# A change to a kernel

A Trainium2 kernel in raw Bass. Each change is traced through the code before it is run; then its result is given, and at the end why.

## The inputs

From the reference program:

~~~python
kernel_name = 'mk_flamingo_gated_d1_seqx_r4_e6a9f2'
~~~

The reference program's inputs, by name, type and shape:

~~~text
x: float32 [4, 512, 256]
ctx_1024: float32 [4, 1024, 256]
g_xattn: float32 [1]
g_ffn: float32 [1]
L0_xattn_cos: float32 [1024, 32]
L0_xattn_sin: float32 [1024, 32]
L0_xattn_ln_lat_g: float32 [256]
L0_xattn_ln_lat_b: float32 [256]
L0_xattn_ln_ctx_g: float32 [256]
L0_xattn_ln_ctx_b: float32 [256]
L0_xattn_Wq: float32 [256, 1024]
L0_xattn_Wkv: float32 [256, 2048]
L0_xattn_Wo: float32 [1024, 256]
L0_xattn_bo: float32 [256]
L0_ffn_w1: float32 [4, 256, 1024]
L0_ffn_b1: float32 [4, 1024]
L0_ffn_w2: float32 [4, 1024, 256]
L0_ffn_b2: float32 [4, 256]
L0_ffn_wr: float32 [256, 4]
L0_ffn_br: float32 [4]
~~~

## The kernel

This version passes the check below. Parts that the changes do not touch are left out, as marked.

~~~python
from contextlib import ExitStack
import concourse.bass as bass
from concourse import mybir
ALU = mybir.AluOpType
ACT = mybir.ActivationFunctionType
F32 = mybir.dt.float32
F32R = mybir.dt.float32r
EPS = 1e-5
CLIP = 11.0
EXP_LOW, EXP_HIGH = 1.6701700790245659e-05, 59874.14171519782
def flamingo_kernel(nc, x, ctx_in, g_xattn, g_ffn, cos, sin, lat_g, lat_b, ctx_g, ctx_b, w_q, w_kv, w_o, b_o,
                    w_1, b_1, w_2, b_2, w_r, b_r, out):
    P = 128
    B, N, D = x.shape
    S = ctx_in.shape[1]
    INNER = w_q.shape[1]
    HALF = cos.shape[1]
    DH = 2 * HALF
    E, _, HID = w_1.shape
    KT = D // P
    UNITS = INNER // (4 * DH)
    UW = 4 * DH
    ST = S // P
    NT = N // P
    CH = 4
    STEPS = 2 * CH
    BS = UNITS * STEPS
    PAIRS = 2 * UNITS
    MT = HID // P
    EARLY = (B - 1) * NT
    TS = 256
    SLOT_TILES = (2 * EARLY * P) // TS + E - 1
    JOBS = SLOT_TILES + E
    assert (P, KT, ST, NT, STEPS, DH, N) == (128, 2, 8, 4, ST, 64, 512)
    with ExitStack() as stack:
        def sb(name, shape, dt=F32):
            return stack.enter_context(nc.sbuf_tensor(name, [P] + shape, dt))
        def ps(name, width):
            return stack.enter_context(nc.psum_tensor(name, [P, width], F32))
        def sem(name):
            return stack.enter_context(nc.semaphore(name))
# ... lines 42 to 61 left out
        acc = sb("acc", [2, 2 * N])
        xacc = sb("xacc", [B * NT, D])
        k_raw = sb("k_raw", [UW])
        rot_c = sb("rot_c", [UW])
# ... lines 66 to 144 left out
        xs_d = nc.dram_tensor("slots_x", [SLOT_TILES * TS, D], F32)
        ys_d = nc.dram_tensor("slots_y", [SLOT_TILES * TS, D], F32)
# ... lines 147 to 170 left out
        l_st = sem("l_st")
# ... lines 172 to 206 left out
        wo_mm = sem("wo_mm")
        wo_out = sem("wo_out")
# ... lines 209 to 264 left out
        def step_no(b, u, s):
            return b * BS + (u * STEPS + s)
        def tile_no(b, t):
            return b * ST + t
        def kv_no(b, u, t):
            return b * BS + (u * ST + t)
        def pair_no(b, p):
            return b * PAIRS + p
        QH = N // 2
        TURN = BS - ST - 6
        NORM, SCALE, LOAD = TURN - 1, TURN - 2, TURN - 4
        L_TURN = TURN + ST
        L_AGG, L_NORM = SCALE - NT - 1, SCALE
        def wait(eng, semaphore, count):
            if not (isinstance(count, int) and count <= 0):
                eng.wait_ge(semaphore, count)
        def k_part(u, t, part):
            return kst[:, u % 2, :, part, t * P:(t + 1) * P]
        HALVES = 2 * B
        EH = EARLY // 2
        R_NORM, R_TURN = STEPS + 1, STEPS + 2
        R_RANK = R_TURN + EH + 1
        LATE_TILE = 4
        PIECE = 2
        PIECES = 4
        def piece_raw(piece):
            return wraw[:, (piece % 2) * 1024:(piece % 2 + 1) * 1024]
        def piece_of(piece, part):
            at = (piece // 2) * 4096 + part * 2048 + (piece % 2) * 1024
            return big[0][:, at:at + 1024]
        def x_row(j):
            return (rows, more)[j // 4 % 2][:, j % 4, :]
        def y_row(n):
            if n < 8:
                return x_row(n)
            if n < 16:
                return acc[:, (n - 8) // 4, (n - 8) % 4 * D:((n - 8) % 4 + 1) * D]
            if n < 20:
                return lat_r[:, n - 16, :]
            return (w_raw[:, n - 20, :] if n < 22 else l_aff[:, n - 22, :])
        def raw_of(job, half):
            store = wraw if job % 2 else pall
            return store[:, half * 2048:(half + 1) * 2048]
        def w_of(job, half, part):
            at = half * 4096 + part * 2048
            return big[job % 2][:, at:at + 2048]
        def attention(eng, before, step):
            before()
            for s in range(STEPS):
                step(0, 0, s, False)
            with eng.Fori(0, B - 1) as b:
                for u in range(1, UNITS + 1):
                    for s in range(STEPS):
                        step(b + u // UNITS, u % UNITS, s, False)
            for u in range(1, UNITS):
                for s in range(STEPS):
                    step(B - 1, u, s, True)
        SLOTS = ST + 3
        def is_first(b, u):
            return isinstance(b, int) and b == 0 and u == 0
        def next_unit(b, u):
            return (b, u + 1) if u + 1 < UNITS else (b + 1, 0)
        def next_pair(b, p):
            return (b, p + 1) if p + 1 < PAIRS else (b + 1, 0)
        block = stack.enter_context(nc.Block())
        @block.sync
        def _(sp):
            def bcast(v):
                return v.rearrange("(a n) -> a n", a=1).to_broadcast([P, v.shape[0]])
            def load_ctx(b, t):
                wait(sp, c_tr, tile_no(b, t) - 3)
                src = ctx_in[b] if isinstance(b, int) else ctx_in[bass.ds(b, 1)].rearrange("a s d -> (a s) d")
                sp.dma_start(rows[:, t % 4, :], src[t * P:(t + 1) * P, :]).then_inc(ld_ctx[t % 4], 16)
            def load_wq(b, u):
                if isinstance(b, int) and b * UNITS + u == 1:
                    sp.wait_ge(wq_ready, 1)
                wait(sp, wo_ready, b * UNITS + u - 1)
                sp.dma_start(w_raw[:], w_q[:, u * UW:(u + 1) * UW].rearrange("(k p) n -> p k n", p=P)).then_inc(ld_wq, 16)
            def load_wo(b, u, last):
                if last and u == UNITS - 1:
                    sp.wait_ge(wo_ready, b * UNITS + u)
                else:
# ... lines 347 to 352 left out
            def load_wkv(u):
                for k in range(KT):
                    sp.dma_start(wkv_raw[:, u, k], w_kv[k * P:(k + 1) * P, :].rearrange("p (w n) -> p w n", w=2)
                                 [:, :, u * UW:(u + 1) * UW]).then_inc(ld_w[u], 16)
            def before():
                load_ctx(0, 0)
                load_ctx(0, 1)
                load_wkv(0)
                load_ctx(0, 2)
                sp.dma_start(cosb[:], cos.rearrange("(t p) c -> p t c", p=P)).then_inc(ld_rope, 16)
                sp.dma_start(sinb[:, :, 1, :], sin.rearrange("(t p) c -> p t c", p=P)).then_inc(ld_rope, 16)
                load_ctx(0, 3)
                sp.dma_start(xacc[:, 0:NT, :], x[0].rearrange("(a p) d -> p a d", p=P)).then_inc(ld_x[0], 16)
                load_wq(0, 0)
                for u in range(1, UNITS):
                    load_wkv(u)
                    load_ctx(0, 3 + u)
                for t in range(3 + UNITS, ST):
                    load_ctx(0, t)
                sp.dma_start(gates2[:, 0:1], bcast(g_xattn)).then_inc(ld_small, 16)
                sp.dma_start(gates2[:, 1:2], bcast(g_ffn)).then_inc(ld_small, 16)
                sp.dma_start(bo_b[:], bcast(b_o)).then_inc(ld_bo, 16)
                sp.dma_start(brb[:], bcast(b_r)).then_inc(ld_small, 16)
                with nc.allow_non_contiguous_dma(reason="small vectors of the experts"):
                    sp.dma_start(b1t[:], b_1.rearrange("e (m p) -> p (e m)", p=P)).then_inc(ld_small, 16)
                    sp.dma_start(wrt[:], w_r.rearrange("(k p) e -> p k e", p=P)).then_inc(ld_small, 16)
                for t in range(1, B):
                    sp.dma_start(xacc[:, t * NT:(t + 1) * NT, :], x[t].rearrange("(a p) d -> p a d", p=P)).then_inc(ld_x[1], 16)
            def step(b, u, s, last):
                if s == 0:
                    nb, nu = next_unit(b, u)
                    if not (last and u == UNITS - 1):
                        load_wq(nb, nu)
                if s == 4:
                    load_wo(b, u, last)
                i = u * STEPS + s
                if not last and 0 <= i - LOAD < ST:
                    load_ctx(b + 1, i - LOAD)
                if last and i == STEPS:
                    sp.wait_ge(zeroed, 1)
                    sp.dma_start(xs_d[:].rearrange("(t p) d -> p t d", p=P),
                                 zeros.unsqueeze(1).to_broadcast([P, SLOT_TILES * TS // P, D])).then_inc(slots_clear, 16)
                if last and u == UNITS - 1:
                    if s == 1:
                        sp.wait_ge(r_owned, 1)
                        expert[0] = sp.value_load(owner[0:1, 0:1], min_val=0, max_val=E - 1)
                    for piece, at in enumerate((1, 1, 4, 5)):
                        if s == at:
                            load_piece(piece, expert[0])
                    if s == 5:
                        load_slots(0)
                        load_slots(1)
            expert = [None]
            def load_piece(piece, e):
                sp.wait_ge(pv_done, (B - 1) * BS + BS - STEPS)
                wait(sp, p_ready, piece - 1)
                k = (1, 4)[piece // 2]
                src = (w_1, w_2)[piece // 2][bass.ds(e, 1)].rearrange("b (a k p) n -> a p (b k) n", a=2, p=P)
                sp.dma_start(piece_raw(piece).rearrange("p (k n) -> p k n", k=k), src[piece % 2]).then_inc(ld_p[piece % 2], 16)
            def load_slots(k):
                for i in range(3):
                    sp.wait_ge(scattered[i], 16 * 8)
                wait(sp, s_tr, k - 1)
                sp.dma_start(x_slots[:, k % 2], xs_d[k * TS:(k + 1) * TS, :].rearrange("(i p) d -> p i d", p=P)
                             ).then_inc(ld_slot[k % 2], 16)
            def load_weights(job):
                if job < SLOT_TILES:
                    e = sp.value_load(owner[0:1, job:job + 1], min_val=0, max_val=E - 1)
                    views = (w_1[bass.ds(e, 1)].rearrange("b (k p) n -> p (b k) n", p=P),
                             w_2[bass.ds(e, 1)].rearrange("b (m p) n -> p (b m) n", p=P))
                else:
                    e = job - SLOT_TILES
                    views = (w_1[e].rearrange("(k p) n -> p k n", p=P), w_2[e].rearrange("(m p) n -> p m n", p=P))
                for half in range(2):
                    if job == 1 and half == 0:
                        sp.wait_ge(p_ready, PIECES)
                    elif job < 3:
                        sp.wait_ge(den_ready if job == 2 else pv_done, B * (PAIRS if job == 2 else BS))
                    else:
                        sp.wait_ge(w_ready[half], job - 2)
                    sp.dma_start(raw_of(job, half).rearrange("p (k n) -> p k n", k=views[half].shape[1]),
                                 views[half]).then_inc(f_ldw[job % 2][half], 16)
            def store_slots(k):
                sp.wait_ge(y_copied, k + 1)
                sp.dma_start(ys_d[k * TS:(k + 1) * TS, :].rearrange("(i p) d -> p i d", p=P),
                             y_st[:, k % 2, :].rearrange("p (i d) -> p i d", i=2)).then_inc(y_stored[k % 2], 16)
            attention(sp, before, step)
            load_weights(1)
            load_weights(2)
            sp.wait_ge(den_ready, B * PAIRS)
            sp.dma_start(b2b, b_2.rearrange("(a e) n -> a e n", a=1).to_broadcast([P, E, D])).then_inc(ld_b2, 16)
            for k in range(SLOT_TILES):
                if k:
                    store_slots(k - 1)
                    load_weights(k + 2)
                if k + 2 < SLOT_TILES:
                    load_slots(k + 2)
            store_slots(SLOT_TILES - 1)
            load_weights(JOBS - 2)
            load_weights(JOBS - 1)
            for t in range(B - 1):
                sp.wait_ge(fin, t + 1)
                sp.dma_start(out[t].rearrange("(a p) d -> p a d", p=P), xacc[:, t * NT:(t + 1) * NT, :]).then_inc(stored, 16)
            for i in range(NT):
                sp.wait_ge(y_out, (E - 1) * NT + i + 1)
                sp.dma_start(out[B - 1][i * P:(i + 1) * P, :], xacc[:, EARLY + i, :]).then_inc(stored, 16)
            sp.wait_ge(stored, 16 * (B - 1 + NT))
        @block.gpsimd
        def _(pool):
            g = nc.gpsimd
            def ctx_scale(b, t):
                pool.wait_ge(c_ag, tile_no(b, t) + 1)
                g.tensor_tensor(c_rs[:, t % 4, 0:1], c_mv[:, t % 4, 1:2], eps[:, 0:1], ALU.add).then_inc(c_e1, 1)
                pool.wait_ge(c_e1, tile_no(b, t) + 1)
                g.tensor_tensor(c_rs[:, t % 4, 1:2], c_rs[:, t % 4, 0:1], mhalf[:, 0:1], ALU.pow).then_inc(c_rstd, 1)
            def lat_scale(b):
                pool.wait_ge(l_ag, b * NT + NT)
                v = l_mv[:, :, 1]
                e1, r, w, e2 = (l_rs[:, i, :] for i in range(4))
                n = [b * 6]
                def chain(ins):
                    n[0] = n[0] + 1
                    ins.then_inc(l_ch, 1)
                    pool.wait_ge(l_ch, n[0])
                chain(g.tensor_tensor(e1, v, eps[:, 0:NT], ALU.add))
                chain(g.tensor_tensor(r, e1, mhalf[:, 0:NT], ALU.pow))
# ... lines 479 to 483 left out
            def wq_low(b, u):
                pool.wait_ge(wq_high, b * UNITS + u + 1)
                g.tensor_tensor(wq[:, 1], w_raw[:], wq[:, 0].bitcast(F32), ALU.subtract).then_inc(wq_ready, 1)
            def wo_low(b, u):
                pool.wait_ge(wo_high, b * UNITS + u + 1)
                g.tensor_tensor(wo[:, 1], w_raw[:], wo[:, 0].bitcast(F32), ALU.subtract).then_inc(wo_ready, 1)
            def rotate(b, u, t):
                n = kv_no(b, u, t)
                kh = k_raw[:].rearrange("p (h a c) -> p h a c", h=4, a=2)
                pool.wait_ge(kraw_out, n + 1)
                g.tensor_tensor(rot_s[:].rearrange("p (h a c) -> p h a c", h=4, a=2), kh[:, :, ::-1, :],
                                sinb[:, t].unsqueeze(1).to_broadcast([P, 4, 2, HALF]), ALU.mult).then_inc(rot2, 1)
                pool.wait_ge(rot1, n + 1)
                pool.wait_ge(rot2, n + 1)
                g.tensor_tensor(k_rot[:], rot_c[:], rot_s[:], ALU.add).then_inc(rot, 1)
            def rows_scale(lo, hi):
                pool.wait_ge(f_kept, hi // NT)
                n = hi - lo
                g.tensor_tensor(f_rs[:, 0, lo:hi], f_mv[:, lo:hi, 1], eps[:, 0:1].to_broadcast([P, n]), ALU.add).then_inc(f_eps, 1)
                pool.wait_ge(f_eps, 1 if lo == 0 else 2)
                g.tensor_tensor(f_rs[:, 1, lo:hi], f_rs[:, 0, lo:hi], mhalf[:, 0:1].to_broadcast([P, n]),
                                ALU.pow).then_inc(f_rstd, 1)
            def piece_low(piece):
                pool.wait_ge(p_high, piece + 1)
                g.tensor_tensor(piece_of(piece, 1), piece_raw(piece), piece_of(piece, 0).bitcast(F32),
                                ALU.subtract).then_inc(p_ready, 1)
            def scatter(n):
                j, r = (n // 2 + 4) % EARLY, n % 2
                if n == 0:
                    pool.wait_ge(r_routed, 1)
                    pool.wait_ge(slots_clear, 16)
                    pool.wait_ge(f_norm, EARLY)
                if n == 16:
                    pool.wait_ge(f_again, 4)
                g.indirect_dma_start(xs_d[:], bass.IndirectOffsetOnAxis(ap=route[:, r, j:j + 1], axis=0),
                                     x_row(j) if n < 16 else more[:, j, :], None,
                                     bounds_check=SLOT_TILES * TS - 1, oob_is_err=False).then_inc(scattered[n // 8], 16)
            def gather(n):
                if n == 0:
                    pool.wait_ge(y_stored[0], 16 * ((SLOT_TILES + 1) // 2))
                    pool.wait_ge(y_stored[1], 16 * (SLOT_TILES // 2))
                    pool.wait_ge(h_mm, SLOT_TILES * MT)
                j, r = n // 2, n % 2
                g.indirect_dma_start(y_row(n), None, ys_d[:],
                                     bass.IndirectOffsetOnAxis(ap=route[:, r, j:j + 1], axis=0),
                                     bounds_check=SLOT_TILES * TS - 1, oob_is_err=False).then_inc(gathered[n // 6], 16)
            def w_low(job, chunk):
                half, c = chunk // 4, chunk % 4
                cols = slice(c * 512, (c + 1) * 512)
                pool.wait_ge(w_high[half], (job - 1) * 4 + c + 1)
                low = g.tensor_tensor(w_of(job, half, 1)[:, cols], raw_of(job, half)[:, cols],
                                      w_of(job, half, 0)[:, cols].bitcast(F32), ALU.subtract)
                if c == 3:
                    low.then_inc(w_ready[half], 1)
            def before():
                g.memset(ident[:], 0.0).then_inc(const, 1)
                g.memset(mhalf[:], -0.5).then_inc(const, 1)
                g.memset(eps[:], EPS).then_inc(const, 1)
                g.memset(ones[:], 1.0).then_inc(const, 1)
                pool.wait_ge(const, 4)
                g.affine_select(out=ident[:], in_=ident[:], compare_op=ALU.not_equal, fill=1.0, base=0,
                                pattern=[[-1, P]], channel_multiplier=1).then_inc(const, 1)
                g.affine_select(out=tri[:], in_=ones[:], compare_op=ALU.is_gt, fill=0.0, base=0,
                                pattern=[[1, P]], channel_multiplier=-1).then_inc(const2, 1)
                g.iota(index[:], pattern=[[1, 16]], base=0, channel_multiplier=0,
                       allow_small_or_imprecise_dtypes=True).then_inc(const2, 1)
                g.iota(spans[:], pattern=[[TS, 6]], base=0, channel_multiplier=0,
                       allow_small_or_imprecise_dtypes=True).then_inc(const2, 1)
                for t in range(SLOTS):
                    if t < ST:
                        ctx_scale(0, t)
                    if t == 3:
                        pool.wait_ge(const, 6)
                    if 0 <= t - 3 < ST:
                        rotate(0, 0, t - 3)
                    if t == 3:
                        lat_scale(0)
                    if t == 5:
                        wq_low(0, 0)
            def step(b, u, s, last):
                i = u * STEPS + s
                make = not (last and u == UNITS - 1)
                if last and R_RANK + 3 <= i < R_RANK + 7:
                    for n in range(2):
                        scatter((i - R_RANK - 3) * 2 + n)
                if make:
                    rotate(*next_unit(b, u), s)
                if s == 3 and make:
                    wq_low(*next_unit(b, u))
                if s == 7:
                    wo_low(b, u)
                if not last and 0 <= i - SCALE < ST:
                    ctx_scale(b + 1, i - SCALE)
                if not last and i == L_NORM - 1:
                    lat_scale(b + 1)
                if last and i == STEPS:
                    pool.wait_ge(c_ready, B * ST)
                    g.memset(zeros, 0.0).then_inc(zeroed, 1)
                    rows_scale(0, EARLY)
                if last and R_RANK + 7 <= i < R_RANK + 10:
                    lo, hi = ((8, 14), (14, 20), (20, 24))[i - R_RANK - 7]
                    for n in range(lo, hi):
                        scatter(n)
                if last and u == UNITS - 1 and PIECE <= s < PIECE + PIECES:
                    piece_low(s - PIECE)
            attention(pool, before, step)
            for job in range(1, JOBS):
                for chunk in range(2 * 4):
                    w_low(job, chunk)
                    if job == 3 and chunk == 0:
                        rows_scale(EARLY, B * NT)
                    if SLOT_TILES < job and chunk == 3:
                        for n in range(8):
                            gather((job - SLOT_TILES - 1) * 8 + n)
        @block.scalar
        def _(act):
            a = nc.scalar
            def bcast(v):
                return v.rearrange("(a n) -> a n", a=1).to_broadcast([P, v.shape[0]])
            def k_split(b, u, t):
                act.wait_ge(k_tr, kv_no(b, u, t) + 1)
                a.activation(k_part(u, t, 0), tr[:, 0:UW].rearrange("p (j s) -> p j s", j=2), ACT.Copy).then_inc(k_out, 1)
            def kv_evac(b, u, t):
                act.wait_ge(kv_ready, kv_no(b, u, t) + 1)
                wait(act, rot, kv_no(b, u, t))
                a.activation(k_raw[:], kv[:, 0:UW], ACT.Copy).then_inc(kraw_out, 1)
                a.activation(val[:, u % 2, t, :], kv[:, UW:2 * UW], ACT.Copy).then_inc(kv_out, 1)
            def ctx_affine(b, t, bank, high=True):
                act.wait_ge(c_tr, tile_no(b, t) + 1)
                wait(act, c_ready, tile_no(b, t))
                for dst in ((ctx_t[:, 0, :, t * P:(t + 1) * P], c_aff) if high else (c_aff,)):
                    for k in range(KT):
                        last = a.activation(dst[:, k, :], bank[:, k * P:(k + 1) * P], ACT.Identity,
                                            scale=affine[:, 2, k:k + 1], bias=affine[:, 3, k:k + 1])
                last.then_inc(c_affd, 1)
            def lat_affine(b, hf, bank):
                act.wait_ge(l_tr, b * 2 + hf + 1)
# ... lines 621 to 626 left out
            def o_round(b, p):
                act.wait_ge(o_norm, pair_no(b, p) + 1)
                a.activation(o_sp[:, 0, p % 2, :], recip[:], ACT.Copy).then_inc(o_high, 1)
# ... lines 630 to 635 left out
            def wq_round(b, u):
                act.wait_ge(ld_wq, (b * UNITS + u + 1) * 16)
                a.activation(wq[:, 0], w_raw[:], ACT.Copy).then_inc(wq_high, 1)
            def wo_round(b, u):
                act.wait_ge(ld_wo, (b * UNITS + u + 1) * 64)
                a.activation(wo[:, 0], w_raw[:], ACT.Copy).then_inc(wo_high, 1)
            def q_round(b, p):
                act.wait_ge(q_mm, pair_no(b, p) + 1)
                a.activation(q_sp[:, p % 2, 0, :], mi[:], ACT.Copy).then_inc(q_high, 1)
# ... lines 645 to 658 left out
            def slots_round(k):
                act.wait_ge(s_tr, k + 1)
                a.activation(x_k[:, k % 2, 0], tr[:].rearrange("p (k n) -> p k n", k=KT), ACT.Copy).then_inc(s_high, 1)
# ... lines 662 to 669 left out
            def piece_round(piece):
                act.wait_ge(ld_p[piece % 2], 16 * (piece // 2 + 1))
                a.activation(piece_of(piece, 0), piece_raw(piece), ACT.Copy).then_inc(p_high, 1)
            def before():
                for i, v in enumerate((lat_g, lat_b, ctx_g, ctx_b)):
                    act.dma_start(affine_raw[i * KT:(i + 1) * KT, :], v.rearrange("(k p) -> k p", p=P)).then_inc(ld_aff, 16)
                wkv_round(0)
                act.wait_ge(aff_turned, 1)
                a.activation(affine[:].rearrange("p v k -> p (v k)"), mi[:, 0:4 * KT], ACT.Copy).then_inc(aff_ready, 1)
                act.wait_ge(aff_ready, 1)
                for t in range(SLOTS):
                    if 0 <= t - 3 < ST:
                        kv_evac(0, 0, t - 3)
                    if 0 <= t - 4 < ST - 1:
                        k_split(0, 0, t - 4)
                    if 0 <= t - 1 < ST:
                        ctx_affine(0, t - 1, sc[0][:, ((t - 1) % 2) * N:((t - 1) % 2 + 1) * N], high=False)
                    if t == 4:
                        wq_round(0, 0)
                    if t in (5, 6):
                        lat_affine(0, t - 5, sc[1][:, (t - 5) * N:(t - 4) * N])
                    if t == 7:
                        q_round(0, 0)
                    if t in (3, 5, 7):
                        wkv_round(t // 2)
            def step(b, u, s, last):
                i = u * STEPS + s
                p, c = u * 2 + s // CH, s % CH
                make = not (last and u == UNITS - 1)
                exps(b, u, s, 0)
                exps(b, u, s, 1)
                if make:
                    kv_evac(*next_unit(b, u), s)
                if s == 0:
                    k_split(b, u, ST - 1)
                elif make:
                    k_split(*next_unit(b, u), s - 1)
                if c == 1 and not (is_first(b, u) and s == 1):
                    o_round(*((b, p - 1) if p else (b - 1, PAIRS - 1)))
                if s == 3 and make:
                    wq_round(*next_unit(b, u))
                if s == 7:
                    wo_round(b, u)
                if is_first(b, u) and s == 4:
                    act.wait_ge(ld_small, 16 * 5)
                    a.activation(gates2[:, 2:4], gates2[:, 0:2], ACT.Tanh).then_inc(tanh_ready, 1)
                if not last and 0 <= i - TURN < ST:
                    ctx_affine(b + 1, i - TURN, tr)
                if not last and 0 <= i - L_TURN < 2:
                    lat_affine(b + 1, i - L_TURN, tr)
                if c == 1 and not (last and p == PAIRS - 1):
                    q_round(*next_pair(b, p))
                if last and R_TURN <= i < R_TURN + EH:
                    x_out(i - R_TURN)
                if last and i == R_RANK + 1:
                    act.wait_ge(f_diff, 1)
                    a.activation(f_tmp[:, 0:EARLY, :], f_logit[:, 0:EARLY, :], ACT.Exp).then_inc(f_exp, 1)
                if last and u == UNITS - 1 and PIECE <= s < PIECE + PIECES:
                    piece_round(s - PIECE)
                if last and i == BS - 1:
                    slots_round(0)
            attention(act, before, step)
            def gelu(n):
                job, m = n // MT, n % MT
                act.wait_ge(h_mm, n + 1)
                routed = job < SLOT_TILES
                h = hb[n % 4][:, 0:TS] if routed else hb[n % 4]
                at = n if routed else n - SLOT_TILES * MT
                bias = (b1k if routed else b1t)[:, at:at + 1]
                a.activation(h, h, ACT.Gelu, bias=bias).then_inc(h_act, 1)
            a.activation(gb[:], b1t[:], ACT.Gelu).then_inc(gb_done, 1)
            act.wait_ge(r_biased, 1)
            a.activation(gbk[:], b1k[:], ACT.Gelu).then_inc(gbk_done, 1)
            for n in range(JOBS * MT):
                job, m = n // MT, n % MT
                gelu(n)
                if job + 1 < JOBS:
                    w_round(job + 1, m)
                if n == 1:
                    o_round(B - 1, PAIRS - 1)
                if job + 1 < SLOT_TILES and m == 3:
                    slots_round(job + 1)
                if job in (LATE_TILE, LATE_TILE + 1) and m == 6:
                    x_out(EH + job - LATE_TILE)
                if job == LATE_TILE + 4 and m == 4:
                    act.wait_ge(f_diff, 2)
                    a.activation(f_tmp[:, EARLY:, :], f_logit[:, EARLY:, :], ACT.Exp).then_inc(f_exp, 1)
        @block.vector
        def _(dve):
            v = nc.vector
            def ctx_stats(b, t):
                dve.wait_ge(ld_ctx[t % 4], b * (16 * ST // 4) + 16 * (t // 4 + 1))
                v.bn_stats(c_bn[:, t % 4, :], rows[:, t % 4, :]).then_inc(c_st, 1)
            def ctx_aggregate(b, t):
                v.bn_aggr(c_mv[:, t % 4, :], c_bn[:, t % 4, :]).then_inc(c_ag, 1)
            def ctx_norm(b, t):
                dve.wait_ge(c_rstd, tile_no(b, t) + 1)
                v.tensor_scalar(rows[:, t % 4, :], rows[:, t % 4, :], c_mv[:, t % 4, 0:1], c_rs[:, t % 4, 1:2],
                                ALU.subtract, ALU.mult).then_inc(c_norm, 1)
            def ctx_low(b, t):
                dve.wait_ge(c_affd, tile_no(b, t) + 1)
                v.tensor_tensor(ctx_t[:, 1, :, t * P:(t + 1) * P], c_aff[:], ctx_t[:, 0, :, t * P:(t + 1) * P].bitcast(F32),
                                ALU.subtract).then_inc(c_ready, 1)
            def ctx_split(t):
                dve.wait_ge(c_affd, t + 1)
                v.tensor_copy(ctx_t[:, 0, :, t * P:(t + 1) * P], c_aff[:]).then_inc(c_high, 1)
                dve.wait_ge(c_high, t + 1)
                v.tensor_tensor(ctx_t[:, 1, :, t * P:(t + 1) * P], c_aff[:], ctx_t[:, 0, :, t * P:(t + 1) * P].bitcast(F32),
                                ALU.subtract).then_inc(c_ready, 1)
            def k_low(b, u, t):
                dve.wait_ge(k_out, kv_no(b, u, t) + 1)
                v.tensor_tensor(k_part(u, t, 1), tr[:, 0:UW].rearrange("p (j s) -> p j s", j=2),
                                k_part(u, t, 0).bitcast(F32), ALU.subtract).then_inc(k_ready, 1)
            def lat_stats(b, t):
                first = isinstance(b, int) and b == 0
                dve.wait_ge(ld_x[0 if first else 1], 16 if first else 16 * (B - 1))
                row = xacc[:, t, :] if isinstance(b, int) else xacc[:, bass.ds(b * NT + t, 1), :].rearrange("p a d -> p (a d)")
                v.bn_stats(l_bn[:, t, :], row).then_inc(l_st, 1)
            def lat_aggregate(b, t):
                v.bn_aggr(l_mv[:, t, :], l_bn[:, t, :]).then_inc(l_ag, 1)
            def lat_norm(b, t):
                dve.wait_ge(l_scale, b + 1)
                row = xacc[:, t, :] if isinstance(b, int) else xacc[:, bass.ds(b * NT + t, 1), :].rearrange("p a d -> p (a d)")
                v.tensor_scalar(lat_r[:, t, :], row, l_mv[:, t, 0:1], l_rs[:, 0, t:t + 1],
                                ALU.subtract, ALU.mult).then_inc(l_norm, 1)
            def lat_low(b, hf):
                dve.wait_ge(l_affd, b * 2 + hf + 1)
                sl = slice(hf * QH, (hf + 1) * QH)
                v.tensor_tensor(lat_t[:, 1, :, sl], l_aff[:], lat_t[:, 0, :, sl].bitcast(F32),
                                ALU.subtract).then_inc(l_ready, 1)
            def wkv_low(u):
                dve.wait_ge(wkv_h, u + 1)
                for w in range(2):
                    cols = slice(w * INNER + u * UW, w * INNER + (u + 1) * UW)
                    last = v.tensor_tensor(wkv[:, 1, :, cols], wkv_raw[:, u, :, w, :], wkv[:, 0, :, cols].bitcast(F32),
                                           ALU.subtract)
                last.then_inc(wkv_ready, 1)
            def rot_cos(b, u, t):
                wait(dve, k_tr, kv_no(b, u, t))
                dve.wait_ge(kv_out, kv_no(b, u, t) + 1)
                v.tensor_tensor(rot_c[:].rearrange("p (h c) -> p h c", h=8), kv[:, 0:UW].rearrange("p (h c) -> p h c", h=8),
                                cosb[:, t].unsqueeze(1).to_broadcast([P, 8, HALF]),
                                ALU.mult).then_inc(rot1, 1)
            def q_low(b, p):
                dve.wait_ge(q_high, pair_no(b, p) + 1)
                v.tensor_tensor(q_sp[:, p % 2, 1, :], mi[:], q_sp[:, p % 2, 0, :].bitcast(F32), ALU.subtract).then_inc(q_ready, 1)
            def clamp(b, u, s, i):
                dve.wait_ge(exp_done[i], step_no(b, u, s) + 1)
                v.tensor_scalar(prob[:, s % 2, i, :], prob[:, s % 2, i, :], EXP_LOW, EXP_HIGH,
                                ALU.max, ALU.min).then_inc(clamped[i], 1)
            def sums(b, u, s, i):
                c, q = s % CH, pair_no(b, u * 2 + s // CH)
                if c == 0:
                    return
# ... lines 824 to 842 left out
            def normalise(b, p):
                dve.wait_ge(pv_done, (pair_no(b, p) + 1) * CH)
                dve.wait_ge(rec_done, pair_no(b, p) + 1)
                v.tensor_tensor(recip[:], pv[:], recip[:], ALU.mult).then_inc(o_norm, 1)
            def o_low(b, p):
                dve.wait_ge(o_high, pair_no(b, p) + 1)
                v.tensor_tensor(o_sp[:, 1, p % 2, :], recip[:], o_sp[:, 0, p % 2, :].bitcast(F32),
                                ALU.subtract).then_inc(o_ready, 1)
            def residual(b, u, hf):
                dve.wait_ge(wo_mm, (b * UNITS + u) * 2 + hf + 1)
                if isinstance(b, int):
                    dst = xacc[:, b * NT + 2 * hf:b * NT + 2 * hf + 2, :]
                else:
                    dst = xacc[:, bass.ds(b * NT + 2 * hf, 2), :]
                v.scalar_tensor_tensor(dst, mi[:].rearrange("p (a d) -> p a d", a=2), tgate, dst,
                                       ALU.mult, ALU.add).then_inc(wo_out, 1)
            def before():
                for t in range(SLOTS):
                    if t < ST:
                        ctx_stats(0, t)
                        dve.wait_ge(c_st, t + 1)
                        ctx_aggregate(0, t)
                    if 0 <= t - 1 < ST:
                        ctx_norm(0, t - 1)
                    if t == 2:
                        wkv_low(0)
                    if 0 <= t - 2 < ST:
                        ctx_split(t - 2)
                    if t == 2:
                        dve.wait_ge(ld_rope, 16 * 2)
                        v.tensor_scalar(sinb[:, :, 0, :], sinb[:, :, 1, :], -1.0, None, ALU.mult).then_inc(const, 1)
                        dve.wait_ge(const, 6)
                        for i in range(NT):
                            lat_stats(0, i)
                            dve.wait_ge(l_st, i + 1)
                            lat_aggregate(0, i)
                    if 0 <= t - 3 < ST:
                        rot_cos(0, 0, t - 3)
                    if 0 <= t - 4 < ST - 1:
                        k_low(0, 0, t - 4)
                    if t == 4:
                        for i in range(NT):
                            lat_norm(0, i)
                    if t in (6, 7):
                        lat_low(0, t - 6)
                    if t == 8:
                        q_low(0, 0)
                    if t in (4, 6, 8):
                        wkv_low((t - 2) // 2)
            def step(b, u, s, last):
                i = u * STEPS + s
                p = u * 2 + s // CH
# ... lines 895 to 980 left out
            def row_at(tile, j):
                return tile[:, j, :] if isinstance(j, int) else tile[:, bass.ds(j, 1), :].rearrange("p a d -> p (a d)")
            def rows_bias(j, first):
                if first == 0:
                    dve.wait_ge(ld_bo, 16)
                row = row_at(xacc, j)
                v.scalar_tensor_tensor(row, bo_b[:], tgate, row, ALU.mult, ALU.add).then_inc(f_bias, 1)
            def rows_stats(j, t):
                v.bn_stats(f_bn[:, t, :], row_at(xacc, j)).then_inc(f_stat, 1)
            def rows_aggregate(t):
                v.bn_aggr(f_mv4[:, t, :], f_bn[:, t, :]).then_inc(f_agg, 1)
            def rows_keep(b):
                dve.wait_ge(f_agg, b * NT + NT)
                dst = f_mv[:, b * NT:(b + 1) * NT, :] if isinstance(b, int) else f_mv[:, bass.ds(b * NT, NT), :]
                v.tensor_copy(dst, f_mv4).then_inc(f_kept, 1)
            def rows_norm(hf):
# ... lines 997 to 1001 left out
                for i in range(2):
# ... lines 1003 to 1005 left out
                    dst = x_row(j) if hf < EH else f_rows[:, j % 4, :]
                    v.tensor_scalar(dst, xacc[:, j, :], f_mv[:, j, 0:1], f_rs[:, 1, j:j + 1],
                                    ALU.subtract, ALU.mult).then_inc(f_norm, 1)
            def rows_again():
                dve.wait_ge(scattered[0], 16 * 8)
                for j in range(4):
                    v.tensor_scalar(more[:, j, :], xacc[:, j, :], f_mv[:, j, 0:1], f_rs[:, 1, j:j + 1],
                                    ALU.subtract, ALU.mult).then_inc(f_again, 1)
            def logits(hf, src):
                dve.wait_ge(f_lmm, hf + 1)
                v.tensor_tensor(f_logit[:, 2 * hf:2 * hf + 2, :], src.rearrange("p (t e) -> p t e", e=E),
                                brb[:].unsqueeze(1).to_broadcast([P, 2, E]), ALU.add).then_inc(f_lout, 1)
            n_chain = [0]
            def chain(ins):
                n_chain[0] += 1
                ins.then_inc(f_chain, 1)
                dve.wait_ge(f_chain, n_chain[0])
            def rank_gates(lo, hi, part=None):
                R = hi - lo
# ... lines 1025 to 1043 left out
            def last_gates(lo, hi, part=None):
                R = hi - lo
# ... lines 1046 to 1065 left out
                    chain(v.tensor_tensor(r_base[:, e:e + 1], r_base[:, e - 1:e], r_tiles[:, e - 1:e], ALU.add))
                v.scalar_tensor_tensor(r_pos, r_base.unsqueeze(1).to_broadcast([P, EARLY, E]), float(TS), before_me,
                                       ALU.mult, ALU.add).then_inc(r_read, 1)
            def route_done():
                dve.wait_ge(r_read, 1)
                rank, gate = f_rank[:, 0:EARLY, :], f_gate[:, 0:EARLY, :]
                v.scalar_tensor_tensor(r_sel[:, 0], rank, 0.0, r_pos, ALU.is_equal, ALU.mult)
                chain(v.scalar_tensor_tensor(r_sel[:, 1], rank, 1.0, r_pos, ALU.is_equal, ALU.mult))
                chain(v.tensor_reduce(r_slot, r_sel, mybir.AxisListType.X, ALU.add))
                v.tensor_copy(route[:], r_slot).then_inc(r_routed, 1)
                v.scalar_tensor_tensor(r_sel[:, 0], rank, 0.0, gate, ALU.is_equal, ALU.mult)
                chain(v.scalar_tensor_tensor(r_sel[:, 1], rank, 1.0, gate, ALU.is_equal, ALU.mult))
                chain(v.tensor_reduce(gate2[:], r_sel, mybir.AxisListType.X, ALU.add))
            def route_owners():
                chain(v.tensor_tensor(r_after, index[:, 0:SLOT_TILES].unsqueeze(2).to_broadcast([P, SLOT_TILES, E - 1]),
                                      r_base[:, 1:E].unsqueeze(1).to_broadcast([P, SLOT_TILES, E - 1]), ALU.is_ge))
                chain(v.tensor_reduce(r_owner, r_after, mybir.AxisListType.X, ALU.add))
                v.tensor_copy(owner[:, 0:SLOT_TILES], r_owner).then_inc(r_owned, 1)
            def route_biases():
                b1e = b1t[:].rearrange("p (e m) -> p e m", e=E)
                for e in range(E):
                    ins = v.scalar_tensor_tensor(r_bias[:, e], r_owner.unsqueeze(2).to_broadcast([P, SLOT_TILES, MT]), float(e),
                                                 b1e[:, e].unsqueeze(1).to_broadcast([P, SLOT_TILES, MT]),
                                                 ALU.is_equal, ALU.mult)
                chain(ins)
                v.tensor_reduce(b1k[:].rearrange("p (k m) -> p k m", m=MT), r_bias.rearrange("p e k m -> p k m e"),
                                mybir.AxisListType.X, ALU.add).then_inc(r_biased, 1)
            def slots_low(k):
                dve.wait_ge(s_high, k + 1)
                v.tensor_tensor(x_k[:, k % 2, 1], tr[:].rearrange("p (k n) -> p k n", k=KT), x_k[:, k % 2, 0].bitcast(F32),
                                ALU.subtract).then_inc(s_ready, 1)
            attention(dve, before, step)
            def x_low(hf):
                dve.wait_ge(f_raw, hf + 1)
                sl = slice((hf - EH) * QH, (hf - EH + 1) * QH)
                v.tensor_tensor(x_t[:, 1, :, sl], tr[:].rearrange("p (k n) -> p k n", k=KT), x_t[:, 0, :, sl].bitcast(F32),
                                ALU.subtract).then_inc(f_xready, 1)
            def b2_sum(e):
                if e == 0:
                    dve.wait_ge(ld_b2, 16)
                    dve.wait_ge(o_ready, B * PAIRS)
                    chain(v.tensor_tensor(csum, b2b[:, 0, :], b2b[:, 1, :], ALU.add))
                else:
                    chain(v.tensor_tensor(csum, csum, b2b[:, e, :], ALU.add))
            def gelu_b1():
                dve.wait_ge(gb_done, 1)
                v.tensor_copy(gb_sp[:, 0, :], gb[:]).then_inc(gbh, 1)
                dve.wait_ge(gbh, 1)
                v.tensor_tensor(gb_sp[:, 1, :], gb[:], gb_sp[:, 0, :].bitcast(F32), ALU.subtract).then_inc(gb_ready, 1)
            def biases(e):
                dve.wait_ge(cs_mm, e + 1)
                ins = v.tensor_tensor(csum, yb[(e + 1) % 2][0][:, 0:D], csum, ALU.add)
                ins.then_inc(cs_out, 1)
                dve.wait_ge(cs_out, e + 1)
                if e == E - 1:
                    chain(v.tensor_scalar(csum, csum, fgate, None, ALU.mult))
            def hidden(n):
                dve.wait_ge(h_act, n + 1)
                wait(dve, y_mm, n - 3)
                routed = n // MT < SLOT_TILES
                w = TS if routed else N
                at = n if routed else n - SLOT_TILES * MT
                c = (gbk if routed else gb)[:, at:at + 1]
# ... lines 1129 to 1137 left out
            def combine(e):
# ... lines 1139 to 1141 left out
                for i in range(NT):
                    row, gate = xacc[:, EARLY + i, :], f_gate[:, EARLY + i, e:e + 1]
                    v.scalar_tensor_tensor(row, yb[e % 2][i // 2][:, (i % 2) * D:(i % 2 + 1) * D], gate, row,
                                           ALU.mult, ALU.add).then_inc(y_out, 1)
            def collect(j):
                if j % 3 == 0:
                    dve.wait_ge(gathered[j // 3], 16 * 6)
                for r in range(2):
                    row = xacc[:, j, :]
                    v.scalar_tensor_tensor(row, y_row(2 * j + r), gate2[:, r, j:j + 1], row, ALU.mult, ALU.add).then_inc(y_took, 1)
                    dve.wait_ge(y_took, 2 * j + r + 1)
            def finish(t):
                if t == B - 1:
                    dve.wait_ge(y_out, (E - 1) * NT)
                dst = xacc[:, t * NT:(t + 1) * NT, :]
                v.tensor_tensor(dst, dst, csum.unsqueeze(1).to_broadcast([P, NT, D]), ALU.add).then_inc(fin, 1)
            COLLECT = [4, 6, 7] + [MT + m for m in (0, 1, 3, 4, 6, 7)] + [2 * MT + m for m in (0, 1, 2)]
# ... lines 1159 to 1208 left out
        def _(pe):
# ... lines 1210 to 1260 left out
            def values(b, u, s):
                c, j, p = s % CH, s // CH, u * 2 + s // CH
                if c == 0:
                    wait(pe, o_norm, pair_no(b, p))
                for i in range(2):
                    pe.wait_ge(clamped[i], step_no(b, u, s) + 1)
                    for g in range(4):
                        half, h = g // 2, g % 2
                        at = (2 * j + h) * DH + half * 32
                        last = mm(pv[g * 32:(g + 1) * 32, :], val[:, u % 2, 2 * c + i, at:at + 32],
                                  prob[:, s % 2, i, h * N:(h + 1) * N], start=c == 0 and i == 0, stop=c == CH - 1 and i == 1)
                last.then_inc(pv_done, 1)
# ... lines 1273 to 1298 left out
            def slots_turn(k):
                pe.wait_ge(ld_slot[k % 2], 16 * (k // 2 + 1))
                for i in range(2):
                    for c in range(KT):
                        last = nc.tensor.transpose(tr[:, c * QH + i * P:c * QH + (i + 1) * P],
                                                   x_slots[:, k % 2, i, c * P:(c + 1) * P], ident[:])
                last.then_inc(s_tr, 1)
# ... lines 1306 to 1315 left out
            def router(hf, bank, at):
# ... lines 1317 to 1321 left out
                last.then_inc(f_lmm, 1)
            def before():
                pe.wait_ge(const, 5)
                pe.wait_ge(ld_aff, 16 * 4)
                nc.tensor.transpose(mi[:, 0:4 * KT], affine_raw, ident[0:4 * KT, 0:4 * KT]).then_inc(aff_turned, 1)
                for t in range(SLOTS):
                    if 0 <= t - 3 < ST:
                        pe.wait_ge(wkv_ready, 1)
                        kv_make(0, 0, t - 3)
                    if 0 <= t - 4 < ST - 1:
                        k_turn(0, 0, t - 4)
                    if 0 <= t - 1 < ST:
                        wait(pe, c_affd, t - 2)
                        ctx_turn(0, t - 1, sc[0][:, ((t - 1) % 2) * N:((t - 1) % 2 + 1) * N])
                    if t in (5, 6):
                        lat_turn(0, t - 5, sc[1][:, (t - 5) * N:(t - 4) * N])
                    if t == 7:
                        q_make(0, 0)
                pe.wait_ge(wkv_ready, UNITS)
            def step(b, u, s, last):
                i = u * STEPS + s
                p, c = u * 2 + s // CH, s % CH
                make = not (last and u == UNITS - 1)
                nb, nu = next_unit(b, u)
                score(b, u, s, 0)
                score(b, u, s, 1)
                turned = not last and 0 <= i - TURN - 1 < ST + 2 or last and R_TURN < i <= R_TURN + EH
                if make and turned:
                    kv_make(nb, nu, s)
                if last and i == R_RANK:
                    pe.wait_ge(f_lout, EH)
                if last and i == R_RANK + 3:
                    pe.wait_ge(r_read, 1)
                if s == 0 or make:
                    if last and turned:
                        router(i - R_TURN - 1, tr, UW // E)
                    elif turned and i - TURN - 1 < ST:
                        pe.wait_ge(c_affd, tile_no(b + 1, i - TURN - 1) + 1)
                    elif turned:
                        pe.wait_ge(l_affd, 2 * (b + 1) + i - L_TURN)
                    k_turn(*((nb, nu, s - 1) if s else (b, u, ST - 1)))
                if make and not turned:
                    kv_make(nb, nu, s)
                if c == 0 and not (is_first(b, u) and s == 0):
                    pe.wait_ge(q_ready, pair_no(b, p) + 1)
                    wait(pe, wo_out, (b * UNITS + u) * 2 - (2 if s == 0 else 0))
                    denominators(*((b, p - 1) if p else (b - 1, PAIRS - 1)))
                if s in (2, 3) and not is_first(b, u):
                    pe.wait_ge(q_ready, pair_no(b, p + 1) + 1)
                    wait(pe, wo_out, (b * UNITS + u) * 2 + s - 4)
                    project(*((b, u - 1) if u else (b - 1, UNITS - 1)), s - 2)
                if c == 1 and not (last and p == PAIRS - 1):
                    wait(pe, den_turned, pair_no(b, p))
                    q_make(*next_pair(b, p))
                if not (is_first(b, u) and s == 0):
                    values(*((b, u, s - 1) if s else (b, u - 1, STEPS - 1) if u else (b - 1, UNITS - 1, STEPS - 1)))
                if not last and TURN <= i < L_TURN + 2:
                    pe.wait_ge(k_ready, kv_no(nb, nu, s - 1) + 1 if s else kv_no(b, u, ST - 1) + 1)
                    if i < L_TURN:
                        ctx_turn(b + 1, i - TURN, tr)
                    else:
                        lat_turn(b + 1, i - L_TURN, tr)
                if last and R_TURN <= i < R_TURN + EH:
                    pe.wait_ge(k_ready, kv_no(nb, nu, s - 1) + 1 if s else kv_no(b, u, ST - 1) + 1)
                    wait(pe, f_lout, i - R_TURN)
                    x_turn(i - R_TURN)
                if last and i == R_RANK + 1:
                    pe.wait_ge(k_ready, kv_no(nb, nu, s - 1) + 1)
                    count_slots()
                if last and i == BS - 1:
                    pe.wait_ge(k_ready, B * BS)
                    slots_turn(0)
            attention(pe, before, step)
            values(B - 1, UNITS - 1, STEPS - 1)
            w1v = [big[i][:, 0:4096].rearrange("p (l k n) -> p l k n", l=2, k=KT) for i in range(2)]
            w2v = [big[i][:, 4096:8192].rearrange("p (l m n) -> p l m n", l=2, m=MT) for i in range(2)]
            def hidden(n):
                job, m = n // MT, n % MT
                routed = job < SLOT_TILES
                if m == 0:
                    if routed:
                        pe.wait_ge(s_ready, job + 1)
                    elif job == SLOT_TILES:
                        pe.wait_ge(f_xready, 2)
                    if job:
                        pe.wait_ge(w_ready[0], job)
                if n == 3:
                    pe.wait_ge(o_norm, B * PAIRS)
                for k in range(KT):
                    last = three(hb[n % 4][:, 0:TS] if routed else hb[n % 4],
                                 lambda l: w1v[job % 2][:, l, k, m * P:(m + 1) * P],
                                 lambda l: x_k[:, job % 2, l, k, :] if routed else x_t[:, l, k, :], k == 0, k == KT - 1)
                last.then_inc(h_mm, 1)
            def outputs(n):
                job, m = n // MT, n % MT
                e = job - SLOT_TILES
                pe.wait_ge(h_ready, n + 1)
                if m == 0:
                    if job:
                        pe.wait_ge(w_ready[1], job)
                    if e < 0:
                        wait(pe, y_copied, job - 1)
                    elif e == 0:
                        pe.wait_ge(f_lout, HALVES)
# ... lines 1426 to 1477 left out
INPUTS = ["x", "ctx_1024", "g_xattn", "g_ffn", "L0_xattn_cos", "L0_xattn_sin", "L0_xattn_ln_lat_g", "L0_xattn_ln_lat_b",
          "L0_xattn_ln_ctx_g", "L0_xattn_ln_ctx_b", "L0_xattn_Wq", "L0_xattn_Wkv", "L0_xattn_Wo", "L0_xattn_bo",
          "L0_ffn_w1", "L0_ffn_b1", "L0_ffn_w2", "L0_ffn_b2", "L0_ffn_wr", "L0_ffn_br"]
def kernel(**inputs):
    import numpy as np
    import concourse.bacc as bacc
    from concourse.bass_utils import run_bass_kernel_spmd
    nc = bacc.Bacc("TRN2", target_bir_lowering=False, num_devices=1)
    arrays, args = {}, []
    for name in INPUTS:
        value = np.ascontiguousarray(inputs[name])
        arrays[f"in_{name}"] = value
        args.append(nc.dram_tensor(f"in_{name}", value.shape, mybir.dt.from_np(value.dtype), kind="ExternalInput").ap())
    shape = inputs["x"].shape
    args.append(nc.dram_tensor("out", shape, F32, kind="ExternalOutput").ap())
# ... lines 1493 to 1495 left out
~~~

## The check

Each version is built for the chip and then run in the instruction-level simulator with its race detector on. The run must end, and the outputs must be finite and agree with the reference within bounds. A version can fail by a data race, a semaphore race, a deadlock, NaN or inf, wrong values, a read of memory that it has not written, or a refusal by the build. The simulator fills memory that was never written with NaN and refuses most reads of bytes that still belong to an earlier tile. The race detector takes semaphore waits and drains, with what follows from them, as order. Queue order serves between TensorE's matmuls and transposes, except in the row-tile case below; on another engine it does not order a compute instruction's write after an earlier compute instruction's read, whatever the distance. It also counts as data races, when nothing orders them, two engines on one PSUM bank and 32-partition quadrant, reads included; two matmuls from different row tiles of one tiling mode into one bank and quadrant; and two Pool instructions in which different Q7 cores both read or both write the same 16 partitions, the cores being counted from each operand's start partition. A wait on an engine's compute instruction covers its earlier compute instructions. Most reads of SBUF or PSUM bytes last written under another tensor's name are refused, padding included.

## Change 1, to the kernel above

~~~diff
--- before.py
+++ after.py
@@ -308,11 +308,11 @@
         def w_of(job, half, part):
             at = half * 4096 + part * 2048
             return big[job % 2][:, at:at + 2048]
-        def attention(eng, before, step):
+        def attention(before, step):
             before()
             for s in range(STEPS):
                 step(0, 0, s, False)
-            with eng.Fori(0, B - 1) as b:
+            for b in range(B - 1):
                 for u in range(1, UNITS + 1):
                     for s in range(STEPS):
                         step(b + u // UNITS, u % UNITS, s, False)
@@ -436,7 +436,7 @@
                 sp.wait_ge(y_copied, k + 1)
                 sp.dma_start(ys_d[k * TS:(k + 1) * TS, :].rearrange("(i p) d -> p i d", p=P),
                              y_st[:, k % 2, :].rearrange("p (i d) -> p i d", i=2)).then_inc(y_stored[k % 2], 16)
-            attention(sp, before, step)
+            attention(before, step)
             load_weights(1)
             load_weights(2)
             sp.wait_ge(den_ready, B * PAIRS)
@@ -586,7 +586,7 @@
                         scatter(n)
                 if last and u == UNITS - 1 and PIECE <= s < PIECE + PIECES:
                     piece_low(s - PIECE)
-            attention(pool, before, step)
+            attention(before, step)
             for job in range(1, JOBS):
                 for chunk in range(2 * 4):
                     w_low(job, chunk)
@@ -728,7 +728,7 @@
                     piece_round(s - PIECE)
                 if last and i == BS - 1:
                     slots_round(0)
-            attention(act, before, step)
+            attention(before, step)
             def gelu(n):
                 job, m = n // MT, n % MT
                 act.wait_ge(h_mm, n + 1)
@@ -783,13 +783,13 @@
             def lat_stats(b, t):
                 first = isinstance(b, int) and b == 0
                 dve.wait_ge(ld_x[0 if first else 1], 16 if first else 16 * (B - 1))
-                row = xacc[:, t, :] if isinstance(b, int) else xacc[:, bass.ds(b * NT + t, 1), :].rearrange("p a d -> p (a d)")
+                row = xacc[:, b * NT + t, :] if isinstance(b, int) else xacc[:, bass.ds(b * NT + t, 1), :].rearrange("p a d -> p (a d)")
                 v.bn_stats(l_bn[:, t, :], row).then_inc(l_st, 1)
             def lat_aggregate(b, t):
                 v.bn_aggr(l_mv[:, t, :], l_bn[:, t, :]).then_inc(l_ag, 1)
             def lat_norm(b, t):
                 dve.wait_ge(l_scale, b + 1)
-                row = xacc[:, t, :] if isinstance(b, int) else xacc[:, bass.ds(b * NT + t, 1), :].rearrange("p a d -> p (a d)")
+                row = xacc[:, b * NT + t, :] if isinstance(b, int) else xacc[:, bass.ds(b * NT + t, 1), :].rearrange("p a d -> p (a d)")
                 v.tensor_scalar(lat_r[:, t, :], row, l_mv[:, t, 0:1], l_rs[:, 0, t:t + 1],
                                 ALU.subtract, ALU.mult).then_inc(l_norm, 1)
             def lat_low(b, hf):
@@ -1094,7 +1094,7 @@
                 dve.wait_ge(s_high, k + 1)
                 v.tensor_tensor(x_k[:, k % 2, 1], tr[:].rearrange("p (k n) -> p k n", k=KT), x_k[:, k % 2, 0].bitcast(F32),
                                 ALU.subtract).then_inc(s_ready, 1)
-            attention(dve, before, step)
+            attention(before, step)
             def x_low(hf):
                 dve.wait_ge(f_raw, hf + 1)
                 sl = slice((hf - EH) * QH, (hf - EH + 1) * QH)
@@ -1391,7 +1391,7 @@
                 if last and i == BS - 1:
                     pe.wait_ge(k_ready, B * BS)
                     slots_turn(0)
-            attention(pe, before, step)
+            attention(before, step)
             values(B - 1, UNITS - 1, STEPS - 1)
             w1v = [big[i][:, 0:4096].rearrange("p (l k n) -> p l k n", l=2, k=KT) for i in range(2)]
             w2v = [big[i][:, 4096:8192].rearrange("p (l m n) -> p l m n", l=2, m=MT) for i in range(2)]
~~~

### Trace

1. The hunks in diff order.
   - `attention` loses its `eng` parameter, and `with eng.Fori(0, B - 1) as b` becomes `for b in range(B - 1)`. Every engine's steps are touched, with every index and wait count derived from `b`.
   - sync, gpsimd: the call becomes `attention(before, step)`.
   - scalar: the same.
   - vector, `lat_stats` and `lat_norm`: the int branch of `row` goes from `xacc[:, t, :]` to `xacc[:, b * NT + t, :]`.
   - vector and tensor: the same call change.
   - No buffer, bank or semaphore is added.

2. Sizes. `scatter` ends at n = 24, so 2*EARLY = 24, EARLY = 12, and with NT = 4, B = 4. `wkv_round(t // 2)` for t = 3, 5, 7 gives units 1, 2, 3, so UNITS = 4. Then BS = 32, PAIRS = 8, TURN = 32-8-6 = 18, SCALE = 16, LOAD = 14, L_TURN = 26, L_NORM = 16 and L_AGG = 11. The Python loop has three trips.

3. Sequence of steps.
   - Prologue: (0,0,0..7).
   - Trip b=0: u=1,2,3 give (0,1..3), and u=4 gives `b + 4 // 4` = 1, `4 % 4` = 0, so (1,0).
   - Trip b=1: (1,1..3), (2,0).
   - Trip b=2: (2,1..3), (3,0).
   - Tail: (3,1..3) with last True.
   
   This is 4*4*8 = 128 steps, each once. The Fori body executes the same list with a register `b`. All five engines call the same helper, so none runs a different number of trips. No printed call retains the old three-argument form.

4. Does any printed test treat an int `b` as meaning block 0 or the last block? The tests are taken in turn.
   - `wait`: `isinstance(count, int) and count <= 0` drops a wait only for a non-positive count. Such a wait is already met, since semaphores start at 0 and only rise here. An example is `wait(sp, wo_ready, b * UNITS + u - 1)`: for (0,2) it is 1 and is kept; for (1,0) it is 3.
   - `is_first` also asks b == 0 and u == 0. In the trips, b=0 comes with u = 1..3, and u=0 comes with b = 1..3, so it stays False there.
   - `load_ctx` takes `ctx_in[b]`, the same [S, D] slab that the `ds` form yields.
   - `load_wq` has `b * UNITS + u == 1`, true only for (0,1). That call comes from `next_unit(0,0)` in the prologue, as before; later values are 2..15.
   
   These close.

5. `lat_stats`. For b = 1, `first` is `isinstance(b, int) and b == 0`, hence False, and the wait is `ld_x[1]` at 16*(B-1) = 48. The sync `before` issues three loads on `ld_x[1]`, for blocks 1, 2 and 3, so 48 is the full total and is reachable, and it means that all have landed. The row is `xacc[:, 4 + t, :]`, the block-1 rows. With the old text it would have been `xacc[:, t, :]`, block 0; the hunk corrects exactly that. For b=0 in `before`, b*NT + t = t, unchanged. For b = 3 the rows are 12..15, within B*NT = 16. The shape is [P, D], as the rearranged form gives, and is legal for VectorE in SBUF.

6. `lat_norm` takes the same index, waits `l_scale >= b + 1`, and writes `lat_r[:, t, :]`. Block 1 waits for 2. On Pool, `lat_scale(b + 1)` runs at i = 15 with `l_ag >= b*NT + NT`, which is 8 for block 1, and `n = [b * 6]` starts the chain at 6. These are plain numbers equal to what the register expressions evaluate to. The rest of `lat_scale` is left out.

7. Other printed users of an int `b` on Vector. `residual` takes `xacc[:, b * NT + 2 * hf:b * NT + 2 * hf + 2, :]`; for b = 2, hf = 1 this is 10:12, equal to `ds(10, 2)`. `rows_keep` takes `f_mv[:, b*NT:(b+1)*NT, :]`, and b = 2 gives 8:12. `row_at` with int j is j itself, with no block-0 assumption. `rows_bias` waits `ld_bo >= 16` when `first == 0`; the caller's argument lies in left-out step lines.

8. Can a negative or out-of-range index arise now that expressions are static? `values` at (1,0,0) uses (b-1, UNITS-1, STEPS-1) = (0,3,7). `project` at (1,0,2) uses (0,3). `o_round` at (1,0,1) uses (0,7). `denominators` at (1,0,0) uses (0,7). Forward, the last non-last step (3,0,7) has i = 7, below LOAD = 14, so `load_ctx(b + 1, ..)` is not reached with b = 3. At (2,1,6), i = 14, so it loads `ctx_in[3]`, inside B = 4. `rotate(*next_unit(2,3), s)` uses (3,0), in range.

9. Could Python state, run once in the Fori body, now advance three times? `n_chain` on Vector is such a counter. A `chain` inside the body would have emitted one frozen immediate. Its printed callers are `route_done`, `route_owners`, `route_biases`, `b2_sum` and `biases`, which belong to routing and the expert phase. If an unseen step did call it in the trips, the counter would follow the increments properly when unrolled. `expert[0]` is set only when last and u == UNITS-1. The Pool `n` list is rebuilt from `b * 6` on every call.

10. Semaphore totals. `ld_wo` reaches 16*64 = 1024 and `k_ready` B*BS = 128; both already appear as immediates in tail or closing waits (`pe.wait_ge(k_ready, B * BS)`), so no larger immediate is introduced. `ld_ctx[t % 4]` for (3,7) is 96 + 32 = 128; eight loads of 16 on each of the four semaphores also give 128.
    The `load_ctx` guard stays: t=0 of block 1 waits `c_tr >= 8 - 3` = 5.

11. Does removing the back edge remove an ordering? The printed code names no drain or barrier, and whether Fori adds one is not shown. The accesses that cross trips need waits of their own. `w_raw` is reused by `load_wq` behind `wo_ready`, which Pool raises after reading it; ScalarE's read is earlier, through `wo_high`. `prob` recurs every two steps, `q_sp` and `val` every one or two units, so the same reuse occurs between u=1, 2 and 3 inside one trip and from the prologue into the first, where no back edge stands. For state once per block, `lat_r` of block 2 is written after `l_scale >= 3`. The PE transposes of block 1 that read it raised `l_tr`, which `lat_affine` awaited, and `lat_low` on Vector awaited `l_affd`, so Vector is already behind those reads. `l_mv` and `l_rs` are read by `lat_norm` for block 1, upstream of that same chain. `l_ag` cannot go ahead of it, since Vector passed `lat_low` first. The `f_mv4` reuse per block sits in left-out step lines, but Vector waits on `clamp` and `k_low` sources many times between.

12. Build limits. SBUF and PSUM are unchanged. Code grows by two bodies per engine; the Trainium skill describes instruction fetch by block, a timing matter, and names no limit on total length.

13. Weighing. No fault follows from the printed lines. The riskiest moved access is `xacc[:, b * NT + t, :]` for b = 1..3, closed by the new index with `ld_x[1] >= 48`. What remains is an unseen `isinstance(b, int)` in left-out lines and any order that Fori might have added. The forecast is that the check passes.

Verdict before the run: it passes the check (chance of passing: 90 in 100).

### Result

The version passed the check. It also gave the right result on a Trainium2 chip.

## Why change 1 passed

A near version failed with a data race:

~~~text
RaceCondition: Single-core race (core 0)
READ(xacc) without proper synchronization with prior op WRITE(xacc) which is DVE instruction #162, but this READ is only synchronized with DVE instructions through #158.
Prior Instruction I-4910 : DVE TensorScalarPtr wait:S[wo_mm]>=1 out=[dt.float32@xacc_set:[[4096, 128], [1, 512]]] in=[dt.float32@mi_set:[[512, 128], [1, 512]], dt.float32@gates2_set+2:[[4, 128], [1, 1]], dt.float32@xacc_set:[[4096, 128], [1, 512]]] op0=AluOpType.mult reverse0=False op1=AluOpType.add reverse1=False apply_transpose=False is_tensor_scalar_addr=False is_scalar_tensor_tensor=True is_tensor_tensor_scan=False negate_second_output=False  update:S[wo_out]++1
[cut]
~~~

From that version to this one:

~~~diff
--- before.py
+++ after.py
@@ -784,5 +784,5 @@
                 first = isinstance(b, int) and b == 0
                 dve.wait_ge(ld_x[0 if first else 1], 16 if first else 16 * (B - 1))
-                row = xacc[:, t, :] if isinstance(b, int) else xacc[:, bass.ds(b * NT + t, 1), :].rearrange("p a d -> p (a d)")
+                row = xacc[:, b * NT + t, :] if isinstance(b, int) else xacc[:, bass.ds(b * NT + t, 1), :].rearrange("p a d -> p (a d)")
                 v.bn_stats(l_bn[:, t, :], row).then_inc(l_st, 1)
             def lat_aggregate(b, t):
@@ -790,5 +790,5 @@
             def lat_norm(b, t):
                 dve.wait_ge(l_scale, b + 1)
-                row = xacc[:, t, :] if isinstance(b, int) else xacc[:, bass.ds(b * NT + t, 1), :].rearrange("p a d -> p (a d)")
+                row = xacc[:, b * NT + t, :] if isinstance(b, int) else xacc[:, bass.ds(b * NT + t, 1), :].rearrange("p a d -> p (a d)")
                 v.tensor_scalar(lat_r[:, t, :], row, l_mv[:, t, 0:1], l_rs[:, 0, t:t + 1],
                                 ALU.subtract, ALU.mult).then_inc(l_norm, 1)
~~~

Unrolling makes `b` a Python int in every trip. The place that could break is code that takes an int `b` to mean block 0. `lat_stats` and `lat_norm` did so with `xacc[:, t, :]`; now `xacc[:, b * NT + t, :]` reads rows 4 to 7 for block 1, up to 12 to 15 for block 3, as the `ds` form does. `first` also tests `b == 0`, so blocks 1 to 3 wait `ld_x[1]` at 48, the sum of their three loads.

The near version kept `xacc[:, t, :]`. Statistics for block 1 then read rows 0 to 3, which `residual` is still updating. The prior write in the message has `wait:S[wo_mm]>=1`, output `xacc_set:[[4096, 128], [1, 512]]` with no offset, and updates `wo_out`: that is `residual(0, 0, 0)` on rows 0 and 1. The reader is not named; it is likely the `bn_stats` of `lat_stats(1, 0)`. In that case both instructions are on VectorE, with waits only through #158 against #162. The rule comes from the check and the message: a read after a write on VectorE needs a wait or an explicit drain; the Trainium skill's VectorE page agrees that its own DRAIN after each op does not make such a read safe. With ordering added, the wrong block would still be normalised (not run).

The trace in hindsight. The forecast was right. Step 5 decided it: it found the int branch that meant block 0, recounted the new rows and the 48, and step 6 carried the index to `lat_norm`. It foresaw the old text's wrong rows, though not that the checker would meet them first as a race with `residual`.

Step 9 is false: "Its printed callers are `route_done`, `route_owners`, `route_biases`, `b2_sum` and `biases`" omits the printed call `chain(v.tensor_tensor(r_base[:, e:e + 1], ...`, which stands after left-out lines, so that the function it belongs to is not certain from the print.

Steps 7, 9 and 11 left doubts on unseen lines: the caller of `rows_bias`, a `chain` in the trips, the reuse of `f_mv4` and any order from `Fori`. The pass settles these for the checker, and the chip's result was right.

To carry over. When a register loop is unrolled in Python, check every `isinstance(b, int)` branch: one written for block 0 alone now serves all blocks, and may read rows that another instruction is still updating.
